# A change to a kernel

A Trainium2 kernel in raw Bass. Each change is traced through the code before it is run; then its result is given, and at the end why.

## The inputs

From the reference program:

~~~python
kernel_name = 'mk_adaln_ffn_d2_seqx_r8_c98f4c'
~~~

The reference program's inputs, by name, type and shape:

~~~text
x: float32 [16, 128, 128]
cond_1024: float32 [16, 128]
L0_cond_weight: float32 [1, 128, 128, 1]
L0_ffn_w_gate: float32 [384, 128]
L0_ffn_w_up: float32 [384, 128]
L0_ffn_w_down: float32 [128, 384]
L1_cond_Wx: float32 [128, 128]
L1_cond_Wh: float32 [128, 128]
L1_cond_b: float32 [128]
L1_ffn_router_w: float32 [8, 128]
L1_ffn_w1: float32 [8, 512, 128]
L1_ffn_b1: float32 [8, 512]
L1_ffn_w2: float32 [8, 128, 512]
L1_ffn_b2: float32 [8, 128]
~~~

## The kernel

This version passes the check below. Parts that the changes do not touch are left out, as marked.

~~~python
from contextlib import ExitStack
import concourse.bass as bass
from concourse import mybir
F32, F16 = mybir.dt.float32, mybir.dt.float16
I8, U8 = mybir.dt.int8, mybir.dt.uint8
I16, U16 = mybir.dt.int16, mybir.dt.uint16
ALU = mybir.AluOpType
ACT = mybir.ActivationFunctionType
X, XY = mybir.AxisListType.X, mybir.AxisListType.XY
P = 128
B = 16
T = 128
TOK = B * T
INNER = 384
NJ = INNER // P
BANK = 512
NK = TOK // BANK
WBLK = 32
NW = 3 * NJ
E, FF = 8, 512
NF = FF // P
WIDTHS = (256, 384, 512, 512, 384)
CH = len(WIDTHS)
START = [sum(WIDTHS[:c]) for c in range(CH + 1)]
TILES = [w // P for w in WIDTHS]
CT = max(WIDTHS)
CTILES = CT // P
FIRST_STEPS = WIDTHS[0] // B
RNN_SLOTS = ((0, 1, 3, 4, 5, 7), range(8), range(8), (0, 1, 2, 4, 5, 6), ())
RNN_FROM = [FIRST_STEPS + E // 2 * sum(len(n) for n in RNN_SLOTS[:c]) for c in range(CH)]
HI_SCALAR = ((3,), (), (3,), (3,), (0, 1, 3))
TS = P // B
SLOTS = E * NF
WS = 256.0
QMAX = 32767.0
TINY = 1e-12
MAGIC = 12582912.0
SIG_MAGIC = 192.0
SIG_MAX = 65535.0 / 65536.0
C_V = 2
EARLY_STEPS = FIRST_STEPS - NK
PIECE = E * NF * P // 4
GROUPS = 4 * E * NF // 8
GROUPS_BY = (4, 4, 4, 5, 6, 7, 13)
WY_V = 10
def program(nc, x, cond, w_cond, w_gate, w_up, w_down, w_x, w_h, b_h, w_router, w1, b1, w2, b2, out):
    ctx = ExitStack()
    with ctx:
        def sb(name, shape, dt=F32):
            return ctx.enter_context(nc.sbuf_tensor(name, shape, dt))
        def sem(name):
            return ctx.enter_context(nc.semaphore(name))
        def sems(names):
            return [sem(n) for n in names.split()]
        banks = [ctx.enter_context(nc.psum_tensor(f"bank{i}", [P, BANK], F32)) for i in range(8)]
        ident = sb("ident", [P, P])
        ident16 = sb("ident16", [P, P], F16)
        experts = sb("experts", [P, E])
        x_sb = sb("x_sb", [P, B, P])
        xT = sb("xT", [P, TOK])
        wc = sb("wc", [P, P])
        y_sb = sb("y_sb", [B, P])
# ... lines 63 to 72 left out
        ws = sb("ws", [P, 3, NW * P // WBLK])
        wT_hi = sb("wT_hi", [P, NW, P], F16)
        wT_lo = sb("wT_lo", [P, NW, P], F16)
        big = sb("big", [P, 3 * NJ * TOK])
        gate2, up2, sig2 = (big[:, i * NJ * TOK:(i + 1) * NJ * TOK] for i in range(3))
        peak = sb("peak", [P, 5, NJ * NK])
        pk1 = sb("pk1", [P, 5])
        pkm = sb("pkm", [P, 5])
        sc = sb("sc", [P, 5, 5])
        x1 = c32[:, :, :].rearrange("p b l -> p (b l)")
        x1_hi, x1_lo = (x_sb[:, :, :].rearrange("p b l -> p (b l)").bitcast(F16)[:, i * TOK:(i + 1) * TOK] for i in range(2))
        acc = wyT
        h32 = q[:, :, :].rearrange("p a n -> p (a n)").bitcast(F32)
        wxh = sb("wxh", [P, 2, P])
        wx_hi = sb("wx_hi", [P, P], F16)
        wx_lo = sb("wx_lo", [P, P], F16)
        NM = E * NF + 1 + E
        misc = sb("misc", [NM, P])
        miscT = sb("miscT", [P, NM])
        rw = sb("rw", [P, E])
        rw_hi = sb("rw_hi", [P, E], F16)
        rw_lo = sb("rw_lo", [P, E], F16)
        b2_all = sb("b2_all", [P, E, P])
        stage = sb("stage", [P, 2, PIECE])
        nat = sb("nat", [P, 4 * SLOTS * P], F16)
        wt = sb("wt", [P, 4 * SLOTS * P], F16)
        g32 = sig2[:, 0:NF * CT].rearrange("p (f n) -> p f n", f=NF)
        g_hi, g_lo = (sig2.bitcast(F16)[:, 2 * NF * CT * (i + 1):2 * NF * CT * (i + 2)].rearrange("p (a f n) -> p a f n", a=2, f=NF)
                      for i in range(2))
        h_hi, h_lo = (up2.bitcast(F16)[:, TOK * i:TOK * (i + 1)] for i in range(2))
        b2_prod = gate2[:, 0:E * P].rearrange("p (e n) -> p e n", e=E)
        b2_sum = gate2[:, E * P:E * P + 2 * CT].rearrange("p (a j n) -> p a j n", a=2, n=P)
        logit = sb("logit", [P, CTILES, E])
        top = sb("top", [P, CTILES, 8])
        topi = sb("topi", [P, CTILES, 8], U16)
        mixd = sb("mixd", [P, 4, CTILES])
        pick = sb("pick", [P, 2, CTILES, E])
        gates = sb("gates", [P, TOK // P, E])
        ld_x = [sem(f"ld_x{i}") for i in range(4)]
        ld_cond, ld_w0, ld_misc, ld_wx, ld_b2, ld_stage0, ld_stage1 = sems(
            "ld_cond ld_w0 ld_misc ld_wx ld_b2 ld_stage0 ld_stage1")
        ld_stage = [ld_stage0, ld_stage1]
        consts, cond_T, cond_sb, norm_in, norm_mm, norm_sb, root_done, norm_done = sems(
            "consts cond_T cond_sb norm_in norm_mm norm_sb root_done norm_done")
        xT_mm, xT_sb, wy_v, wy_s, c_mm, c_v, c_s, cT_mm, cq_done, q_hi_v, q_hi_s, q_done = sems(
            "xT_mm xT_sb wy_v wy_s c_mm c_v c_s cT_mm cq_done q_hi_v q_hi_s q_done")
        w_scales, wdeq, wT_mm, wT_hi_done, wT_done, misc_T, misc_sb = sems(
            "w_scales wdeq wT_mm wT_hi_done wT_done misc_T misc_sb")
        pk_part, pk_all, scale_done, dve_step, pool_step = sems("pk_part pk_all scale_done dve_step pool_step")
        gu_mm, gu_sb, gateq, upq, sig_done, g2_done, p_pool, g2q, p_done, oq, o_hi_done, o_lo_done, o_lo_v = sems(
            "gu_mm gu_sb gateq upq sig_done g2_done p_pool g2q p_done oq o_hi_done o_lo_done o_lo_v")
        down_mm, x1_done, x1_hi_done, x1_lo_done, x1T_mm = sems("down_mm x1_done x1_hi_done x1_lo_done x1T_mm")
        nat_done, small_w, nat_T, wt_done = sems("nat_done small_w nat_T wt_done")
        rnn_mm, h32_done, h_hi_done, h_lo_done = sems("rnn_mm h32_done h_hi_done h_lo_done")
        logits_mm, logit_sb, top_done, margin_done, mix_done, pick_done, gates_done = sems(
            "logits_mm logit_sb top_done margin_done mix_done pick_done gates_done")
        hid_mm, g32_done, g_hi_done, hi_v, g_lo_done, y_mm, added, b2_summed, b2_added, stored = sems(
            "hid_mm g32_done g_hi_done hi_v g_lo_done y_mm added b2_summed b2_added stored")
        ps_rnn = banks[0]
        ps_y = [banks[1], banks[2]]
        ps_logits = banks[3]
        ps_h = banks[4:8]
        ps_pk = banks[7]
        Q_HI_SCALAR = (2, 3)
        P_POOL, PEAK_AFTER = (1, 3, 5), (2, 4, 5)
        DOWN_BANKS = [0, 4, 1, 2, 3]
        GU_BANKS = [4, 5, 6, 0, 1, 2]
        w1T_hi, w1T_lo, w2T_hi, w2T_lo = (wt[:, i * SLOTS * P:(i + 1) * SLOTS * P] for i in range(4))
        def q16(t, dt=I16):
            return t.bitcast(dt)[:, 0::2]
        def blk(t, n):
            return t[:, BANK * n:BANK * (n + 1)]
        def third(t, n):
            return t[:, TOK * n:TOK * (n + 1)]
        def group_bank(n):
            return banks[(4 if n < GROUPS_BY[-1] else 1) + n % 2][:, :].bitcast(F16)
        def sixth(t, n):
            return t[:, TOK // 2 * n:TOK // 2 * (n + 1)]
        SIG_FROM = (0, 1, 2, 4, 6)
        SIG_PIECES = len(SIG_FROM) - 1
        def piece(t, n):
            return t[:, TOK // 2 * SIG_FROM[n]:TOK // 2 * SIG_FROM[n + 1]]
        def tokens(t, k):
            return t.rearrange("p (j n) -> p j n", j=NJ)[:, :, BANK * k:BANK * (k + 1)]
        def chunk_of(t, c):
            return t.rearrange("p (j n) -> p j n", j=NJ)[:, :, START[c]:START[c + 1]]
        def time_major(t, k):
            return t.rearrange("p (t b) -> p b t", b=B)[:, 4 * k:4 * k + 4, :]
        def batches(t):
            return t.rearrange("p (b n) -> p b n", n=P)
        o_hi = gate2.bitcast(F16)[:, 0:NJ * TOK]
        o_lo = gate2.bitcast(F16)[:, NJ * TOK:2 * NJ * TOK]
        def chunks(eng, pair):
            for c in range(CH):
                pair(c, 0, c > 0)
                with eng.Fori(1, E // 2 - (c == CH - 1)) as e2:
                    pair(c, e2, True)
            pair(CH - 1, E // 2 - 1, True)
        def is_first(e2):
            return isinstance(e2, int) and e2 == 0
        def added_before(c, e2, par):
            if is_first(e2):
                return NK + E * START[c] // P - (2 - par) * TILES[c - 1]
            return e2 * (2 * TILES[c]) + (NK + E * START[c] // P - (2 - par) * TILES[c])
        def rnn_step(c, e2, s):
            if s not in RNN_SLOTS[c]:
                return None
            return e2 * len(RNN_SLOTS[c]) + (RNN_FROM[c] + RNN_SLOTS[c].index(s))
        def rnn_column(c, step):
            return (step + -RNN_FROM[c]) * B
        def hi_made(c, e2, s, scalar):
            made = [sum((f in HI_SCALAR[i]) == scalar for f in range(NF)) for i in range(CH)]
            return e2 * (2 * made[c]) + (E * sum(made[:c]) + s // NF * made[c]
                                         + sum((f in HI_SCALAR[c]) == scalar for f in range(s % NF + 1)))
        block = ctx.enter_context(nc.Block())
        @block.sync
        def _(sp):
            sp.dma_start(wc[:, :], w_cond.rearrange("a o i c -> (a o) (i c)")).then_inc(ld_cond, 16)
            sp.dma_start(y_sb[:, :], cond).then_inc(ld_cond, 16)
            for h in range(4):
                sp.dma_start(x_sb[:, 4 * h:4 * h + 4, :],
                             x[4 * h:4 * h + 4].rearrange("b p l -> p b l")).then_inc(ld_x[h], 16)
            sp.dma_start(wn[:, 0:NJ, :], w_gate.rearrange("(j p) i -> p j i", p=P)).then_inc(ld_w0, 16)
            sp.dma_start(wn[:, NJ:2 * NJ, :], w_up.rearrange("(j p) i -> p j i", p=P)).then_inc(ld_w0, 16)
            sp.dma_start(wn[:, 2 * NJ:NW, :], w_down.rearrange("p (j i) -> p j i", j=NJ)).then_inc(ld_w0, 16)
            sp.dma_start(wxh[:, 0, :], w_x).then_inc(ld_wx, 16)
            sp.dma_start(wxh[:, 1, :], w_h).then_inc(ld_wx, 16)
            sp.dma_start(misc[0:E * NF, :], b1.rearrange("e (f p) -> (e f) p", p=P)).then_inc(ld_misc, 16)
            sp.dma_start(misc[E * NF:E * NF + 1, :], b_h.rearrange("(a n) -> a n", a=1)).then_inc(ld_misc, 16)
            sp.dma_start(misc[E * NF + 1:NM, :], w_router).then_inc(ld_misc, 16)
            sp.dma_start(b2_all[:, :, :].rearrange("p e n -> p (e n)"),
                         b2.rearrange("e n -> (e n)").partition_broadcast(P)).then_inc(ld_b2, 16)
            for i in range(8):
                if i >= 2:
                    sp.wait_ge(nat_done, 2 * (i - 1))
                if i < 4:
                    src = w1[2 * i:2 * i + 2].rearrange("e (f p) h -> p (e f) h", p=P)
                    dst = stage[:, i % 2, :].rearrange("p (n h) -> p n h", h=P)
                else:
                    src = w2[2 * (i - 4):2 * (i - 4) + 2].rearrange("e h f -> h e f")
                    dst = stage[:, i % 2, :].rearrange("p (e f) -> p e f", f=FF)
                sp.dma_start(dst, src).then_inc(ld_stage[i % 2], 16)
            for c in range(CH):
                for j in range(TILES[c]):
                    tile = START[c] // P + j
                    if c < CH - 1:
                        sp.wait_ge(b2_added, c + 1)
                    else:
                        sp.wait_ge(added, NK + E * TOK // P - TILES[c] + j + 1)
                    sp.dma_start(out[:, TS * tile:TS * (tile + 1), :].rearrange("b t h -> t b h"),
                                 acc[:, tile, :]).then_inc(stored, 16)
            sp.wait_ge(stored, 16 * TOK // P)
        @block.gpsimd
        def _(pool):
            pool_n = [0]
            def link(ins):
                pool_n[0] += 1
                ins.then_inc(pool_step, 1)
                pool.wait_ge(pool_step, pool_n[0])
            G = nc.gpsimd
            link(G.memset(ident[:, :], 0.0))
            G.affine_select(out=ident[:, :], in_=ident[:, :], compare_op=ALU.not_equal, fill=1.0, base=0,
                            pattern=[[-1, P]], channel_multiplier=1).then_inc(consts, 1)
            G.iota(experts[:, :], [[1, E]], base=0, channel_multiplier=0,
                   allow_small_or_imprecise_dtypes=True).then_inc(consts, 1)
            pool.wait_ge(consts, 2)
            G.tensor_copy(ident16[:, :], ident[:, :]).then_inc(consts, 1)
            def split(hi, lo, src):
                link(G.tensor_scalar(src, src, WS, 0.0, ALU.mult, ALU.add))
                link(G.tensor_scalar(hi, src, 1.0, 0.0, ALU.mult, ALU.add))
                return G.tensor_tensor(lo, src, hi, ALU.subtract)
            pool.wait_ge(ld_wx, 32)
            split(wx_hi[:, :], wx_lo[:, :], wxh[:, 0, :]).then_inc(small_w, 1)
            G.tensor_scalar(wxh[:, 1, :], wxh[:, 1, :], WS, 0.0, ALU.mult, ALU.add).then_inc(small_w, 1)
            pool.wait_ge(w_scales, 1)
            for n, to in ((0, NJ), (NJ, NW)):
                wb = wn[:, n:to, :].rearrange("p n (k i) -> p (n k) i", i=WBLK)
                inverse, scale = (ws[:, i, 4 * n:4 * to].unsqueeze(2).to_broadcast([P, 4 * (to - n), WBLK]) for i in (1, 2))
                link(G.tensor_tensor(wb, wb, inverse, ALU.mult))
                link(G.tensor_scalar(wb, wb, 1.0, MAGIC, ALU.mult, ALU.add))
                link(G.tensor_scalar(wb, wb, 1.0, -MAGIC, ALU.mult, ALU.add))
                G.tensor_tensor(wb, wb, scale, ALU.mult).then_inc(wdeq, 1)
            pool.wait_ge(ld_b2, 16)
            link(G.tensor_scalar(b2_all[:, :, :], b2_all[:, :, :], WS, 0.0, ALU.mult, ALU.add))
            for i in range(8):
                pool.wait_ge(ld_stage[i % 2], 16 * (i // 2 + 1))
                for n in range(PIECE // BANK):
                    at = 2 * (i // 4) * SLOTS * P + PIECE * (i % 4) + BANK * n
                    split(nat[:, at:at + BANK], nat[:, at + SLOTS * P:at + SLOTS * P + BANK],
                          stage[:, i % 2, BANK * n:BANK * (n + 1)]).then_inc(nat_done, 1)
            pool.wait_ge(upq, NJ)
            for n in P_POOL:
                link(G.tensor_scalar(sixth(up2, n), sixth(up2, n), 1.0, -MAGIC, ALU.mult, ALU.add))
            for n in P_POOL:
                pool.wait_ge(g2q, n)
                link(G.tensor_scalar(sixth(sig2, n), sixth(sig2, n), 1.0, -MAGIC, ALU.mult, ALU.add))
                G.tensor_tensor(sixth(up2, n), sixth(sig2, n), sixth(up2, n), ALU.mult).then_inc(p_pool, 1)
            pool.wait_ge(o_hi_done, CH)
            pool.wait_ge(o_lo_done, CH - 1)
            pool.wait_ge(o_lo_v, 1)
            def split_states(i):
                pool.wait_ge(h32_done, 4 * i + 4)
                at = slice(4 * i * B, 4 * (i + 1) * B)
                G.tensor_copy(h_hi[:, at], h32[:, at]).then_inc(h_hi_done, 1)
                pool.wait_ge(h_hi_done, i + 1)
                G.tensor_tensor(h_lo[:, at], h32[:, at], h_hi[:, at], ALU.subtract).then_inc(h_lo_done, 1)
            def sum_b2(c, j):
                tile = START[c] // P + j
                gate = gates[:, tile, :].unsqueeze(2).to_broadcast([P, E, P])
                link(G.tensor_tensor(b2_prod, b2_all[:, :, :], gate, ALU.mult))
                for n in (4, 2):
                    link(G.tensor_tensor(b2_prod[:, 0:n, :], b2_prod[:, 0:n, :], b2_prod[:, n:2 * n, :], ALU.add))
                G.tensor_tensor(b2_sum[:, c % 2, j, :], b2_prod[:, 0, :], b2_prod[:, 1, :], ALU.add).then_inc(b2_summed, 1)
                pool.wait_ge(b2_summed, tile + 1)
            done = FIRST_STEPS // 4
            for i in range(done):
                split_states(i)
            for c in range(CH):
                to = (RNN_FROM[c + 1] if c < CH - 1 else T) // 4
                for i in range(done, min(done + 3, to)):
                    split_states(i)
                done = min(done + 3, to)
                pool.wait_ge(gates_done, c + 1)
                if c >= 2:
                    pool.wait_ge(b2_added, c - 1)
                for j in range(TILES[c]):
                    sum_b2(c, j)
                    if done < to:
                        split_states(done)
                        done += 1
                for i in range(done, to):
                    split_states(i)
                done = to
        @block.scalar
        def _(act):
            A = nc.scalar.activation
            def take_group(n):
                act.wait_ge(nat_T, n + 1)
                A(wt[:, 1024 * n:1024 * (n + 1)], group_bank(n), ACT.Copy).then_inc(wt_done, 1)
            nc.scalar.preload_act_table(ACT.Sqrt)
            act.wait_ge(cond_sb, 2)
            for b in range(WY_V, B):
# ... lines 315 to 328 left out
            def take_weights(n):
                act.wait_ge(wT_mm, n + 1)
                A(wT_hi[:, NJ * n:NJ * (n + 1), :].rearrange("p j o -> p (j o)"), banks[4 + n][:, 0:NJ * P],
                  ACT.Copy).then_inc(wT_hi_done, 1)
# ... lines 333 to 348 left out
            for n in range(SIG_PIECES):
                A(piece(gate2, n), piece(gate2, n), ACT.Copy, scale=sc[:, 1, 4:5], bias=MAGIC).then_inc(gateq, 1)
                act.wait_ge(gateq, n + 1)
                A(piece(sig2, n), q16(piece(gate2, n)), ACT.Sigmoid, scale=sc[:, 1, 2:3]).then_inc(sig_done, 1)
            act.wait_ge(scale_done, 3)
            for n in range(NJ):
# ... lines 355 to 364 left out
            def low_byte(c):
                act.wait_ge(oq, c + 1)
                A(chunk_of(o_lo, c), chunk_of(up2.bitcast(U8)[:, 0::4], c), ACT.Copy).then_inc(o_lo_done, 1)
# ... lines 368 to 371 left out
            def first_step(r):
                act.wait_ge(rnn_mm, r + 1)
                at = slice(r * B, (r + 1) * B)
                A(h32[:, at], ps_rnn[:, at], ACT.Tanh, bias=bias_h, scale=1 / WS).then_inc(h32_done, 1)
            for r in range(EARLY_STEPS):
                first_step(r)
            for k in range(NK):
                first_step(EARLY_STEPS + k)
                act.wait_ge(x1T_mm, k + 1)
                A(acc[:, 4 * k:4 * k + 4, :].rearrange("p j h -> p (j h)"), banks[4 + k][:, :], ACT.Copy).then_inc(added, 1)
            def pair(c, e2, prev):
                first = is_first(e2)
                w = WIDTHS[c]
                for s in range(2 * NF):
                    f = s % NF
                    slot = c * SLOTS + e2 * 2 * NF + s
                    step = rnn_step(c, e2, s)
                    if step is not None:
                        act.wait_ge(rnn_mm, step + 1)
                        A(h32[:, bass.ds(step * B, B)], ps_rnn[:, bass.ds(rnn_column(c, step), B)], ACT.Tanh,
                          bias=bias_h, scale=1 / WS).then_inc(h32_done, 1)
                    act.wait_ge(hid_mm, slot + 1)
                    bias = miscT[:, bass.ds(e2 * 2 * NF + s, 1)]
                    A(g32[:, f, 0:w], ps_h[f][:, 0:w], ACT.Gelu, bias=bias, scale=1 / WS).then_inc(g32_done, 1)
                    if f in HI_SCALAR[c]:
                        A(g_hi[:, s // NF, f, 0:w], ps_h[f][:, 0:w], ACT.Gelu, bias=bias, scale=1 / WS).then_inc(g_hi_done, 1)
                    if first and s == NF + 1:
                        act.wait_ge(margin_done, c + 1)
                        A(mixd[:, 1, 0:TILES[c]], mixd[:, 0, 0:TILES[c]], ACT.Tanh, scale=0.5 / WS).then_inc(mix_done, 1)
            chunks(act, pair)
        @block.vector
        def _(dve):
            dve_n = [0]
            def link(ins):
                dve_n[0] += 1
                ins.then_inc(dve_step, 1)
                dve.wait_ge(dve_step, dve_n[0])
            V = nc.vector
            def peak_to_scale(i, n, unit, meanwhile=lambda: None):
                V.tensor_reduce(pk1[:, i:i + 1], peak[:, i, 0:n], X, ALU.max).then_inc(pk_part, 1)
                unit(sc[:, i, 0:1])
                link(V.tensor_scalar(sc[:, i, 1:2], sc[:, i, 0:1], 1.0 / QMAX, None, ALU.mult))
                meanwhile()
                dve.wait_ge(pk_all, i + 1)
                link(V.tensor_reduce(pkm[:, i:i + 1], ps_pk[:, 0:P], X, ALU.max))
                link(V.tensor_scalar(sc[:, i, 2:3], pkm[:, i:i + 1], sc[:, i, 1:2], TINY, ALU.mult, ALU.max))
                link(V.reciprocal(sc[:, i, 3:4], sc[:, i, 2:3]))
                V.tensor_scalar(sc[:, i, 4:5], sc[:, i, 3:4], sc[:, i, 0:1], None, ALU.mult).then_inc(scale_done, 1)
                dve.wait_ge(scale_done, i + 1)
            def block_peak(i, n, t):
                link(V.tensor_reduce(peak[:, i, n:n + 1], t, X, ALU.max, apply_absolute_value=True))
# ... lines 423 to 428 left out
            for b in range(WY_V):
                V.tensor_scalar(wyT[:, b, :], wcT[:, :], yT[:, b:b + 1], None, ALU.mult).then_inc(wy_v, 1)
                if b == 5:
                    dve.wait_ge(norm_mm, 1)
                    V.tensor_scalar(nrm[:, 0, :], banks[1][:, 0:B], 1e-8, None, ALU.add).then_inc(norm_sb, 1)
            dve.wait_ge(norm_sb, 1)
            dve.wait_ge(root_done, 1)
# ... lines 436 to 441 left out
            def weight_scales():
                dve.wait_ge(ld_w0, 48)
                wb = wn[:, :, :].rearrange("p n (k i) -> p (n k) i", i=WBLK)
                link(V.tensor_reduce(ws[:, 0, :], wb, X, ALU.max, apply_absolute_value=True))
                link(V.tensor_scalar(ws[:, 0, :], ws[:, 0, :], 1.0 / 7.0, TINY, ALU.mult, ALU.max))
                link(V.tensor_scalar(ws[:, 2, :], ws[:, 0, :], WS, None, ALU.mult))
                V.reciprocal(ws[:, 1, :], ws[:, 0, :]).then_inc(w_scales, 1)
# ... lines 449 to 461 left out
            for k in range(NK):
# ... lines 463 to 465 left out
                else:
                    dve.wait_ge(cq_done, k + 1)
                    V.tensor_scalar(time_major(qhi, k), ck, -MAGIC, None, ALU.add).then_inc(q_hi_v, 1)
                    dve.wait_ge(q_hi_v, k + 1)
                V.scalar_tensor_tensor(time_major(qlo, k), ck, -MAGIC, time_major(qhi, k), ALU.add,
                                       ALU.subtract).then_inc(q_done, 1)
                for n in (0,) if k == 1 else (1, 2) if k == 3 else ():
                    dve.wait_ge(wT_hi_done, n + 1)
                    wj = slice(NJ * n, NJ * (n + 1))
                    V.tensor_tensor(wT_lo[:, wj, :].rearrange("p j o -> p (j o)"), banks[4 + n][:, 0:NJ * P],
                                    wT_hi[:, wj, :].rearrange("p j o -> p (j o)"), ALU.subtract).then_inc(wT_done, 1)
            def peak_gate_up(i, k):
                dve.wait_ge(gu_sb, (i - 1) * NJ * NK + NJ * (k + 1))
                link(V.tensor_reduce(peak[:, i, k:k + 1], tokens((gate2, up2)[i - 1], k), XY, ALU.max,
                                     apply_absolute_value=True))
            def round_sigmoid(n):
                dve.wait_ge(sig_done, n + 1)
                link(V.tensor_scalar(piece(sig2, n), piece(sig2, n), SIG_MAX, SIG_MAGIC, ALU.min, ALU.add))
# ... lines 484 to 495 left out
            for n in range(SIG_PIECES):
                if n > 0:
                    round_sigmoid(n)
                V.tensor_tensor(piece(sig2, n), q16(piece(gate2, n)), q16(piece(sig2, n), U16), ALU.mult).then_inc(g2_done, 1)
                dve.wait_ge(g2_done, n + 1)
                block_peak(3, n, piece(sig2, n))
# ... lines 502 to 505 left out
            for n in range(2 * NJ):
                if n not in P_POOL:
# ... lines 508 to 510 left out
                    done += 1
                    dve.wait_ge(p_done, done)
                    block_peak(4, n, sixth(up2, n))
                for i, m in enumerate(P_POOL):
# ... lines 515 to 518 left out
            def quantise_o(c):
                V.tensor_scalar(chunk_of(up2, c), chunk_of(up2, c), sc[:, 4, 4:5], MAGIC, ALU.mult, ALU.add).then_inc(oq, 1)
                dve.wait_ge(oq, c + 1)
                V.tensor_scalar(chunk_of(o_hi, c), chunk_of(up2.bitcast(I8)[:, 1::4], c), 256.0, None,
                                ALU.mult).then_inc(o_hi_done, 1)
            def make_x1(c):
                at = slice(START[c], START[c + 1])
                dve.wait_ge(down_mm, c + 1)
                V.scalar_tensor_tensor(x1[:, at], banks[DOWN_BANKS[c]][:, 0:WIDTHS[c]], pk1[:, 0:1], xT[:, at], ALU.mult,
                                       ALU.add).then_inc(x1_done, 1)
                dve.wait_ge(x1_done, c + 1)
                V.tensor_copy(x1_hi[:, at], x1[:, at]).then_inc(x1_hi_done, 1)
                dve.wait_ge(x1_hi_done, c + 1)
                V.tensor_tensor(x1_lo[:, at], x1[:, at], x1_hi[:, at], ALU.subtract).then_inc(x1_lo_done, 1)
            for c in range(CH):
                quantise_o(c)
# ... lines 535 to 538 left out
            make_x1(CH - 3)
            V.tensor_copy(chunk_of(o_lo, CH - 1), chunk_of(up2.bitcast(U8)[:, 0::4], CH - 1)).then_inc(o_lo_v, 1)
            make_x1(CH - 2)
            make_x1(CH - 1)
# ... lines 543 to 545 left out
            def take_logits(c):
                dve.wait_ge(logits_mm, c + 1)
                V.tensor_copy(logit[:, 0:TILES[c], :].rearrange("p j e -> p (j e)"),
                              ps_logits[:, 0:TILES[c] * E]).then_inc(logit_sb, 1)
            def find_top(c):
                for j in range(TILES[c]):
                    V.max(top[:, j, :], logit[:, j, :]).then_inc(top_done, 1)
            def find_experts(c):
                V.tensor_tensor(mixd[:, 0, 0:TILES[c]], top[:, 0:TILES[c], 0], top[:, 0:TILES[c], 1], ALU.subtract).then_inc(margin_done, 1)
                for j in range(TILES[c]):
                    V.max_index(topi[:, j, :], top[:, j, :], logit[:, j, :]).then_inc(top_done, 1)
            def mark_experts(c):
                n = TILES[c]
                for a in range(2):
                    V.tensor_tensor(pick[:, a, 0:n, :], topi[:, 0:n, a:a + 1].to_broadcast([P, n, E]),
                                    experts[:, :].unsqueeze(1).to_broadcast([P, n, E]),
                                    ALU.is_equal).then_inc(pick_done, 1)
            def mix(c):
                n = TILES[c]
                dve.wait_ge(mix_done, c + 1)
                V.tensor_scalar(mixd[:, 2, 0:n], mixd[:, 1, 0:n], 0.5 / WS, 0.5 / WS, ALU.mult, ALU.add).then_inc(pick_done, 1)
                V.tensor_scalar(mixd[:, 3, 0:n], mixd[:, 1, 0:n], -0.5 / WS, 0.5 / WS, ALU.mult, ALU.add).then_inc(pick_done, 1)
                dve.wait_ge(pick_done, 6 * c + 4)
                for a in range(2):
                    V.tensor_tensor(pick[:, a, 0:n, :], pick[:, a, 0:n, :],
                                    mixd[:, 2 + a, 0:n].unsqueeze(2).to_broadcast([P, n, E]),
                                    ALU.mult).then_inc(pick_done, 1)
                dve.wait_ge(pick_done, 6 * c + 6)
                V.tensor_tensor(gates[:, START[c] // P:START[c + 1] // P, :], pick[:, 0, 0:n, :], pick[:, 1, 0:n, :],
                                ALU.add).then_inc(gates_done, 1)
                dve.wait_ge(gates_done, c + 1)
            def add_gated(c, e, j, par):
                tile = START[c] // P + j
                g = gates[:, tile:tile + 1, bass.ds(e, 1)].rearrange("p a b -> p (a b)")
                a = acc[:, tile, :]
                V.scalar_tensor_tensor(a, ps_y[par][:, P * j:P * (j + 1)], g, a, ALU.mult, ALU.add).then_inc(added, 1)
            def add_b2(c, left=0):
                dve.wait_ge(b2_summed, START[c + 1] // P)
                dve.wait_ge(added, NK + E * START[c + 1] // P - left * TILES[c])
                a = acc[:, START[c] // P:START[c + 1] // P, :]
                V.tensor_tensor(a, a, b2_sum[:, c % 2, 0:TILES[c], :], ALU.add).then_inc(b2_added, 1)
            def pair(c, e2, prev):
                first = is_first(e2)
                w = WIDTHS[c]
                for s in range(2 * NF):
                    f, par = s % NF, s // NF
                    slot = c * SLOTS + e2 * 2 * NF + s
                    if prev and f < 2:
                        cc, e = (c - 1, E - 2 + par) if first else (c, e2 * 2 - 2 + par)
                        if f == 0:
                            dve.wait_ge(y_mm, slot - NF)
                            dve.wait_ge(added, added_before(c, e2, par))
                        for j in (range(TILES[cc] // 2), range(TILES[cc] // 2, TILES[cc]))[f]:
                            add_gated(cc, e, j, par)
                    if first and s == 1:
                        take_logits(c)
                    if first and s == 7 and c > 0:
                        add_b2(c - 1)
                    if isinstance(e2, int) and not first and s == 6:
                        add_b2(c, 2)
                    if first and s == 2:
                        dve.wait_ge(logit_sb, c + 1)
                    if first and s == 3:
                        dve.wait_ge(top_done, 2 * START[c] // P + TILES[c])
                    if first and s == 4:
                        dve.wait_ge(top_done, 2 * START[c + 1] // P)
                    if first and s == 6:
                        mix(c)
                    if f not in HI_SCALAR[c]:
                        dve.wait_ge(g32_done, slot + 1)
                        V.tensor_copy(g_hi[:, par, f, 0:w], g32[:, f, 0:w]).then_inc(hi_v, 1)
                        dve.wait_ge(hi_v, hi_made(c, e2, s, False))
                    else:
                        dve.wait_ge(g_hi_done, hi_made(c, e2, s, True))
                    V.tensor_tensor(g_lo[:, par, f, 0:w], g32[:, f, 0:w], g_hi[:, par, f, 0:w],
                                    ALU.subtract).then_inc(g_lo_done, 1)
                    if first and s == 2:
                        find_top(c)
                    if first and s == 3:
                        find_experts(c)
                    if first and s == 4:
                        mark_experts(c)
            chunks(dve, pair)
            dve.wait_ge(b2_added, CH)
            for par in range(2):
                dve.wait_ge(y_mm, CH * SLOTS - NF + par * NF)
                dve.wait_ge(added, NK + E * TOK // P - (2 - par) * TILES[-1])
                for j in range(TILES[-1]):
                    add_gated(CH - 1, E - 2 + par, j, par)
        @block.tensor
        def _(pe):
            def mm(o, l, r, start, stop=True):
                return nc.tensor.matmul(o, l, r, start=start, stop=stop, skip_group_check=True)
            def mm3(o, l_hi, l_lo, r_hi, r_lo, start=True, r_lo_ready=None):
                mm(o, l_hi, r_hi, start)
                mm(o, l_lo, r_hi, False)
                if r_lo_ready:
                    pe.wait_ge(*r_lo_ready)
                return mm(o, l_hi, r_lo, False)
            def spread_peak(i):
                pe.wait_ge(pk_part, i + 1)
                mm(ps_pk[:, 0:P], pk1[:, i:i + 1].to_broadcast([P, P]), ident[:, :], True).then_inc(pk_all, 1)
            def transpose_group(n):
                if n % (GROUPS // 2) == 0:
                    pe.wait_ge(nat_done, 8 if n == 0 else 16)
                if n >= 2:
                    pe.wait_ge(wt_done, n - 1)
                for m in range(8):
                    last = nc.tensor.transpose(group_bank(n)[:, P * m:P * (m + 1)],
                                               nat[:, 1024 * n + P * m:1024 * n + P * (m + 1)], ident16[:, :])
                last.then_inc(nat_T, 1)
# ... lines 657 to 660 left out
            pe.wait_ge(norm_in, 2)
            mm(banks[1][:, 0:B], wc2[:, :], y2[:, :], True).then_inc(norm_mm, 1)
            for b in range(B):
                if b % 4 == 0:
                    pe.wait_ge(ld_x[b // 4], 16)
                if b == 4:
                    pe.wait_ge(norm_sb, 1)
                pe.wait_ge(*((wy_v, b + 1) if b < WY_V else (wy_s, b - WY_V + 1)))
                last = mm(banks[b // 4][:, P * (b % 4):P * (b % 4 + 1)], wyT[:, b, :], x_sb[:, b, :], True)
                if b % 4 == 3:
# ... lines 671 to 675 left out
            for k in range(NK):
                pe.wait_ge(*((c_v, k + 1) if k < C_V else (c_s, k - C_V + 1)))
                for b in range(4 * k, 4 * k + 4):
                    last = nc.tensor.transpose(banks[k][:, P * (b % 4):P * (b % 4 + 1)], c32[:, b, :], ident[:, :])
# ... lines 680 to 682 left out
            for n in range(3):
                pe.wait_ge(wdeq, min(n, 1) + 1)
                for j in range(NJ):
                    last = nc.tensor.transpose(banks[4 + n][:, P * j:P * (j + 1)], wn[:, NJ * n + j, :], ident[:, :])
                last.then_inc(wT_mm, 1)
            for n in range(2 * NJ * NK):
# ... lines 689 to 703 left out
                mm3(banks[GU_BANKS[n % 6]][:, :], wT_hi[:, w, :], wT_lo[:, w, :], blk(qhi, k), blk(qlo, k),
                    r_lo_ready=(q_done, NK) if n == 0 else None).then_inc(gu_mm, 1)
            pe.wait_ge(gu_sb, 2 * NJ * NK)
            spread_peak(2)
# ... lines 708 to 712 left out
            spread_peak(4)
            def input_part(first, to):
                at = slice(B * first, B * to)
                mm3(ps_rnn[:, 0:B * (to - first)], wx_hi[:, :], wx_lo[:, :], x1_hi[:, at], x1_lo[:, at])
            w_h32 = wxh[:, 1, :]
            def first_step(r):
                if r:
                    pe.wait_ge(h32_done, r)
                state = h32[:, B * (r - 1):B * r] if r else yT[:, :]
                mm(ps_rnn[:, B * r:B * (r + 1)], w_h32, state, False).then_inc(rnn_mm, 1)
            for c in range(CH):
                if c == 2:
# ... lines 725 to 728 left out
                for p, (part, w) in enumerate(((o_hi, wT_hi), (o_hi, wT_lo), (o_lo, wT_hi), (o_lo, wT_lo))):
                    if p == 2:
                        pe.wait_ge(*((o_lo_done, c + 1) if c < CH - 1 else (o_lo_v, 1)))
                    if c >= 2:
                        first_step((c - 2) * 4 + p)
# ... lines 734 to 737 left out
            for k in range(NK):
                first_step(EARLY_STEPS + k)
                pe.wait_ge(x1_done, CH if k == NK - 1 else CH - 1)
                for j in range(4 * k, 4 * k + 4):
                    last = nc.tensor.transpose(banks[4 + k][:, P * (j % 4):P * (j % 4 + 1)], x1[:, P * j:P * (j + 1)], ident[:, :])
# ... lines 743 to 747 left out
            def logits(c):
                for j in range(TILES[c]):
                    t = slice(START[c] + P * j, START[c] + P * (j + 1))
                    o = ps_logits[:, E * j:E * (j + 1)]
                    mm(o, h_hi[:, t], rw_hi[:, :], j == 0)
                    mm(o, h_hi[:, t], rw_lo[:, :], False)
                    mm(o, h_lo[:, t], rw_hi[:, :], False)
                    last = mm(o, h_lo[:, t], rw_lo[:, :], False)
                last.then_inc(logits_mm, 1)
            def down(e, par, f, tiles):
                w = bass.ds(e * FF + f * P, P)
                for j in range(tiles):
                    o = ps_y[par][:, P * j:P * (j + 1)]
                    tile = slice(P * j, P * (j + 1))
                    mm(o, g_hi[:, par, f, tile], w2T_hi[:, w], f == 0 and j == 0)
                    mm(o, g_hi[:, par, f, tile], w2T_lo[:, w], False)
                    last = mm(o, g_lo[:, par, f, tile], w2T_hi[:, w], False)
                last.then_inc(y_mm, 1)
            def pair(c, e2, prev):
                first = is_first(e2)
                for s in range(2 * NF):
                    f, par = s % NF, s // NF
                    slot = c * SLOTS + e2 * 2 * NF + s
                    if 0 < c < CH - 1 and first and s == 0:
                        pe.wait_ge(h32_done, RNN_FROM[c])
                        input_part(RNN_FROM[c], RNN_FROM[c + 1])
                    if prev or s >= NF:
                        e = e2 * 2 + par - 1 if not first else (E - 1 if par == 0 else 0)
                        tiles = TILES[c - 1] if first and par == 0 else TILES[c]
                        if c == 0 and first and f == 0:
                            pe.wait_ge(wt_done, GROUPS)
                        if f == 0 and prev:
                            pe.wait_ge(added, added_before(c, e2, par))
                        pe.wait_ge(g_lo_done, slot - NF + 1)
                        down(e, 1 - par, f, tiles)
                    step = rnn_step(c, e2, s)
                    if step is not None:
                        pe.wait_ge(h32_done, step)
                        mm(ps_rnn[:, bass.ds(rnn_column(c, step), B)], w_h32, h32[:, bass.ds((step - 1) * B, B)],
                           False).then_inc(rnn_mm, 1)
                    if first and s == 0:
                        pe.wait_ge(h_lo_done, START[c + 1] // (4 * B))
                    w = bass.ds(e2 * 2 * FF + s * P, P)
                    t = slice(START[c], START[c + 1])
                    mm3(ps_h[f][:, 0:WIDTHS[c]], w1T_hi[:, w], w1T_lo[:, w], h_hi[:, t], h_lo[:, t]).then_inc(hid_mm, 1)
                    if first and s == 0:
                        if prev:
                            pe.wait_ge(logit_sb, c)
                        logits(c)
            pe.wait_ge(h32_done, FIRST_STEPS)
            pe.wait_ge(x1_lo_done, CH)
            input_part(FIRST_STEPS, RNN_FROM[1])
            pe.wait_ge(added, NK)
            pe.wait_ge(wt_done, GROUPS // 2)
            chunks(pe, pair)
            pe.wait_ge(added, NK + E * TOK // P - 2 * TILES[-1])
            for f in range(NF):
                pe.wait_ge(g_lo_done, CH * SLOTS - NF + f + 1)
                down(E - 1, 1, f, TILES[-1])
def kernel(x, cond_1024, L0_cond_weight, L0_ffn_w_gate, L0_ffn_w_up, L0_ffn_w_down, L1_cond_Wx, L1_cond_Wh, L1_cond_b,
# ... lines 808 to 816 left out
    aps = [nc.dram_tensor(n, a.shape, mybir.dt.from_np(a.dtype), kind="ExternalInput").ap() for n, a in arrays.items()]
    out = nc.dram_tensor("out_block", x.shape, F32, kind="ExternalOutput").ap()
# ... lines 819 to 822 left out
~~~

## The check

Each version is built for the chip and then run in the instruction-level simulator with its race detector on. The run must end, and the outputs must be finite and agree with the reference within bounds. A version can fail by a data race, a semaphore race, a deadlock, NaN or inf, wrong values, a read of memory that it has not written, or a refusal by the build. The simulator fills memory that was never written with NaN and refuses most reads of bytes that still belong to an earlier tile.

## Change 1, to the kernel above

~~~diff
--- before.py
+++ after.py
@@ -38,6 +38,7 @@
 SIG_MAGIC = 192.0
 SIG_MAX = 65535.0 / 65536.0
 C_V = 2
+B2_LO = 32
 EARLY_STEPS = FIRST_STEPS - NK
 PIECE = E * NF * P // 4
 GROUPS = 4 * E * NF // 8
@@ -92,7 +93,9 @@
         rw = sb("rw", [P, E])
         rw_hi = sb("rw_hi", [P, E], F16)
         rw_lo = sb("rw_lo", [P, E], F16)
-        b2_all = sb("b2_all", [P, E, P])
+        b2_in = sb("b2_in", [B2_LO + 1, E * P])
+        b2_rows = sb("b2_rows", [B2_LO + 1, E * P], F16)
+        ones = sb("ones", [B2_LO + 1, P], F16)
         stage = sb("stage", [P, 2, PIECE])
         nat = sb("nat", [P, 4 * SLOTS * P], F16)
         wt = sb("wt", [P, 4 * SLOTS * P], F16)
@@ -100,8 +103,6 @@
         g_hi, g_lo = (sig2.bitcast(F16)[:, 2 * NF * CT * (i + 1):2 * NF * CT * (i + 2)].rearrange("p (a f n) -> p a f n", a=2, f=NF)
                       for i in range(2))
         h_hi, h_lo = (up2.bitcast(F16)[:, TOK * i:TOK * (i + 1)] for i in range(2))
-        b2_prod = gate2[:, 0:E * P].rearrange("p (e n) -> p e n", e=E)
-        b2_sum = gate2[:, E * P:E * P + 2 * CT].rearrange("p (a j n) -> p a j n", a=2, n=P)
         logit = sb("logit", [P, CTILES, E])
         top = sb("top", [P, CTILES, 8])
         topi = sb("topi", [P, CTILES, 8], U16)
@@ -126,8 +127,8 @@
         rnn_mm, h32_done, h_hi_done, h_lo_done = sems("rnn_mm h32_done h_hi_done h_lo_done")
         logits_mm, logit_sb, top_done, margin_done, mix_done, pick_done, gates_done = sems(
             "logits_mm logit_sb top_done margin_done mix_done pick_done gates_done")
-        hid_mm, g32_done, g_hi_done, hi_v, g_lo_done, y_mm, added, b2_summed, b2_added, stored = sems(
-            "hid_mm g32_done g_hi_done hi_v g_lo_done y_mm added b2_summed b2_added stored")
+        hid_mm, g32_done, g_hi_done, hi_v, g_lo_done, y_mm, added, b2_zeroed, b2_ready, stored = sems(
+            "hid_mm g32_done g_hi_done hi_v g_lo_done y_mm added b2_zeroed b2_ready stored")
         ps_rnn = banks[0]
         ps_y = [banks[1], banks[2]]
         ps_logits = banks[3]
@@ -200,8 +201,9 @@
             sp.dma_start(misc[0:E * NF, :], b1.rearrange("e (f p) -> (e f) p", p=P)).then_inc(ld_misc, 16)
             sp.dma_start(misc[E * NF:E * NF + 1, :], b_h.rearrange("(a n) -> a n", a=1)).then_inc(ld_misc, 16)
             sp.dma_start(misc[E * NF + 1:NM, :], w_router).then_inc(ld_misc, 16)
-            sp.dma_start(b2_all[:, :, :].rearrange("p e n -> p (e n)"),
-                         b2.rearrange("e n -> (e n)").partition_broadcast(P)).then_inc(ld_b2, 16)
+            sp.wait_ge(b2_zeroed, 1)
+            for row in (0, B2_LO):
+                sp.dma_start(b2_in[row:row + 1, :], b2.rearrange("(a e) n -> a (e n)", a=1)).then_inc(ld_b2, 16)
             for i in range(8):
                 if i >= 2:
                     sp.wait_ge(nat_done, 2 * (i - 1))
@@ -215,10 +217,7 @@
             for c in range(CH):
                 for j in range(TILES[c]):
                     tile = START[c] // P + j
-                    if c < CH - 1:
-                        sp.wait_ge(b2_added, c + 1)
-                    else:
-                        sp.wait_ge(added, NK + E * TOK // P - TILES[c] + j + 1)
+                    sp.wait_ge(added, NK + E * START[c + 1] // P - TILES[c] + j + 1)
                     sp.dma_start(out[:, TS * tile:TS * (tile + 1), :].rearrange("b t h -> t b h"),
                                  acc[:, tile, :]).then_inc(stored, 16)
             sp.wait_ge(stored, 16 * TOK // P)
@@ -241,6 +240,8 @@
                 link(G.tensor_scalar(src, src, WS, 0.0, ALU.mult, ALU.add))
                 link(G.tensor_scalar(hi, src, 1.0, 0.0, ALU.mult, ALU.add))
                 return G.tensor_tensor(lo, src, hi, ALU.subtract)
+            G.memset(b2_in[:, :], 0.0).then_inc(b2_zeroed, 1)
+            link(G.memset(ones[:, :], 1.0))
             pool.wait_ge(ld_wx, 32)
             split(wx_hi[:, :], wx_lo[:, :], wxh[:, 0, :]).then_inc(small_w, 1)
             G.tensor_scalar(wxh[:, 1, :], wxh[:, 1, :], WS, 0.0, ALU.mult, ALU.add).then_inc(small_w, 1)
@@ -252,8 +253,11 @@
                 link(G.tensor_scalar(wb, wb, 1.0, MAGIC, ALU.mult, ALU.add))
                 link(G.tensor_scalar(wb, wb, 1.0, -MAGIC, ALU.mult, ALU.add))
                 G.tensor_tensor(wb, wb, scale, ALU.mult).then_inc(wdeq, 1)
-            pool.wait_ge(ld_b2, 16)
-            link(G.tensor_scalar(b2_all[:, :, :], b2_all[:, :, :], WS, 0.0, ALU.mult, ALU.add))
+            pool.wait_ge(ld_b2, 32)
+            link(G.tensor_scalar(b2_in[:, :], b2_in[:, :], WS, 0.0, ALU.mult, ALU.add))
+            link(G.tensor_scalar(b2_rows[:, :], b2_in[:, :], 1.0, 0.0, ALU.mult, ALU.add))
+            G.tensor_tensor(b2_rows[B2_LO:B2_LO + 1, :], b2_in[B2_LO:B2_LO + 1, :], b2_rows[B2_LO:B2_LO + 1, :],
+                            ALU.subtract).then_inc(b2_ready, 1)
             for i in range(8):
                 pool.wait_ge(ld_stage[i % 2], 16 * (i // 2 + 1))
                 for n in range(PIECE // BANK):
@@ -276,33 +280,8 @@
                 G.tensor_copy(h_hi[:, at], h32[:, at]).then_inc(h_hi_done, 1)
                 pool.wait_ge(h_hi_done, i + 1)
                 G.tensor_tensor(h_lo[:, at], h32[:, at], h_hi[:, at], ALU.subtract).then_inc(h_lo_done, 1)
-            def sum_b2(c, j):
-                tile = START[c] // P + j
-                gate = gates[:, tile, :].unsqueeze(2).to_broadcast([P, E, P])
-                link(G.tensor_tensor(b2_prod, b2_all[:, :, :], gate, ALU.mult))
-                for n in (4, 2):
-                    link(G.tensor_tensor(b2_prod[:, 0:n, :], b2_prod[:, 0:n, :], b2_prod[:, n:2 * n, :], ALU.add))
-                G.tensor_tensor(b2_sum[:, c % 2, j, :], b2_prod[:, 0, :], b2_prod[:, 1, :], ALU.add).then_inc(b2_summed, 1)
-                pool.wait_ge(b2_summed, tile + 1)
-            done = FIRST_STEPS // 4
-            for i in range(done):
+            for i in range(T // 4):
                 split_states(i)
-            for c in range(CH):
-                to = (RNN_FROM[c + 1] if c < CH - 1 else T) // 4
-                for i in range(done, min(done + 3, to)):
-                    split_states(i)
-                done = min(done + 3, to)
-                pool.wait_ge(gates_done, c + 1)
-                if c >= 2:
-                    pool.wait_ge(b2_added, c - 1)
-                for j in range(TILES[c]):
-                    sum_b2(c, j)
-                    if done < to:
-                        split_states(done)
-                        done += 1
-                for i in range(done, to):
-                    split_states(i)
-                done = to
         @block.scalar
         def _(act):
             A = nc.scalar.activation
@@ -579,11 +558,6 @@
                 g = gates[:, tile:tile + 1, bass.ds(e, 1)].rearrange("p a b -> p (a b)")
                 a = acc[:, tile, :]
                 V.scalar_tensor_tensor(a, ps_y[par][:, P * j:P * (j + 1)], g, a, ALU.mult, ALU.add).then_inc(added, 1)
-            def add_b2(c, left=0):
-                dve.wait_ge(b2_summed, START[c + 1] // P)
-                dve.wait_ge(added, NK + E * START[c + 1] // P - left * TILES[c])
-                a = acc[:, START[c] // P:START[c + 1] // P, :]
-                V.tensor_tensor(a, a, b2_sum[:, c % 2, 0:TILES[c], :], ALU.add).then_inc(b2_added, 1)
             def pair(c, e2, prev):
                 first = is_first(e2)
                 w = WIDTHS[c]
@@ -599,10 +573,6 @@
                             add_gated(cc, e, j, par)
                     if first and s == 1:
                         take_logits(c)
-                    if first and s == 7 and c > 0:
-                        add_b2(c - 1)
-                    if isinstance(e2, int) and not first and s == 6:
-                        add_b2(c, 2)
                     if first and s == 2:
                         dve.wait_ge(logit_sb, c + 1)
                     if first and s == 3:
@@ -626,7 +596,6 @@
                     if first and s == 4:
                         mark_experts(c)
             chunks(dve, pair)
-            dve.wait_ge(b2_added, CH)
             for par in range(2):
                 dve.wait_ge(y_mm, CH * SLOTS - NF + par * NF)
                 dve.wait_ge(added, NK + E * TOK // P - (2 - par) * TILES[-1])
@@ -759,7 +728,9 @@
                 for j in range(tiles):
                     o = ps_y[par][:, P * j:P * (j + 1)]
                     tile = slice(P * j, P * (j + 1))
-                    mm(o, g_hi[:, par, f, tile], w2T_hi[:, w], f == 0 and j == 0)
+                    if f == 0:
+                        mm(o, ones[:, :], b2_rows[:, bass.ds(e * P, P)], j == 0)
+                    mm(o, g_hi[:, par, f, tile], w2T_hi[:, w], False)
                     mm(o, g_hi[:, par, f, tile], w2T_lo[:, w], False)
                     last = mm(o, g_lo[:, par, f, tile], w2T_hi[:, w], False)
                 last.then_inc(y_mm, 1)
@@ -776,6 +747,7 @@
                         tiles = TILES[c - 1] if first and par == 0 else TILES[c]
                         if c == 0 and first and f == 0:
                             pe.wait_ge(wt_done, GROUPS)
+                            pe.wait_ge(b2_ready, 1)
                         if f == 0 and prev:
                             pe.wait_ge(added, added_before(c, e2, par))
                         pe.wait_ge(g_lo_done, slot - NF + 1)
~~~

### Trace

**Step 1. The hunks.**
- `B2_LO = 32`: a partition index.
- `b2_all` gives way to `b2_in` [33, 1024] fp32, `b2_rows` [33, 1024] fp16 and `ones` [33, 128] fp16.
- The views `b2_prod` and `b2_sum` of `gate2` go.
- Semaphores `b2_summed` and `b2_added` become `b2_zeroed` and `b2_ready`.
- Sync waits `b2_zeroed >= 1`, then loads `b2` into rows 0 and 32; `ld_b2` reaches 32.
- Stores of `acc` wait on `added` for every chunk.
- GpSimd memsets `b2_in` and `ones`.
- GpSimd scales `b2_in`, casts to `b2_rows`, subtracts on row 32, increments `b2_ready`.
- GpSimd loses `sum_b2`; `split_states` runs for i = 0..31.
- Vector loses `add_b2`, its two calls and `wait_ge(b2_added, CH)`.
- `down` gains a `ones` × `b2_rows` matmul into `ps_y[par]`, which takes the start flag.
- Tensor waits `b2_ready >= 1`.

**Step 2. Who writes the new buffers?** `G.memset(b2_in[:, :], 0.0).then_inc(b2_zeroed, 1)` covers all 33 rows. The two DMAs follow `sp.wait_ge(b2_zeroed, 1)` and name different rows. `pool.wait_ge(ld_b2, 32)` is the full count of both, so both rows have landed.

The two linked `tensor_scalar` calls write `b2_in` and then all of `b2_rows`, each completing before the next. The subtract reads row 32 of both and writes row 32 of `b2_rows` in place.

Does the memset leave a same-engine hazard with the later scale? The chain memset → `b2_zeroed` → DMA → `ld_b2` → `pool.wait_ge` orders them. `ones` is linked before anything later on GpSimd, so it is complete when `b2_ready` rises.

**Step 3. Can the new Sync wait deadlock?** Before the memset, GpSimd runs only the `ident`, `experts` and `ident16` setup, with waits on its own `pool_step` and `consts`. The memset sits ahead of `pool.wait_ge(ld_wx, 32)`, and the `ld_wx` DMAs are issued before the new Sync wait. The stage loads are only delayed by it. No cycle forms.

**Step 4. Are the operands legal?** GpSimd touches SBUF only. The subtract's three operands all start at partition 32. The matmul has `lhsT` [33, 128] and `rhs` [33, 128], both fp16 from partition 0, with a [128, 128] fp32 output inside one bank. The Trainium skill ("TensorE: Matmul & The Clock Gate") requires the tile's row position to match where both operands start and its column to match the output's start; all are 0.

`bass.ds(e * P, P)` has the same form as `bass.ds(e * FF + f * P, P)` in `down`. With e at most 7 it ends at 1024, the width of `b2_rows`. Space per partition: 4096 bytes removed, 4096 + 2048 + 256 = 6400 added, a growth of 2304; the total cannot be formed because lines 63 to 72 are left out.

**Step 5. The value.** Row 0 holds fp16(256·b2), rows 1–31 hold 0, and row 32 holds 256·b2 minus its fp16 rounding. A column of ones sums these to about 256·b2[e] on all 128 token partitions.

`add_gated` multiplies `ps_y` by `gates[tile, e]`, which carries 1/WS from `mix`. The old code formed the sum over e of `gates`·(256·b2[e]). The new code adds the same term once per expert, because it is issued only at `f == 0`. The output layout agrees: partitions are tokens (`g_hi[..., tile]` is `lhsT`), columns are the hidden index n.

**Step 6. Start flags.** The Trainium skill ("PSUM — Partial Sum Buffer") says a start clears the written-bits of the whole bank on the quadrants written; a later matmul overwrites where the bit is clear and adds where it is set. It also says matmuls complete in program order.
- f=0, j=0: the bias matmul starts, clears the bank and writes columns 0–127; the three products add.
- f=0, j=1: no start, columns 128–255 are clear, so the bias overwrites and the products add.
- f=0, j=3 (four-tile chunks): likewise for columns 384–511.
- f=1..3: the bits are set and everything adds.

Each expert's group begins at f=0, so every reuse of `ps_y` is cleared once.

**Step 7. Is `b2_rows` ready for the first read?** At c=0, `pair(0, 0, False)`, the condition `prev or s >= NF` first holds at s=4, f=0. There `c == 0 and first and f == 0` holds and `pe.wait_ge(b2_ready, 1)` precedes `down(0, 0, 0, 2)`. Every later `down` follows it on the same queue. `b2_ready` has one increment. The bias matmul sits after the same `added` and `g_lo_done` waits as the product it displaced as first writer of the bank.

**Step 8. The store waits.** TILES = (2, 3, 4, 4, 3), START/P = 0, 2, 5, 9, 13, 16, NK = 4. `added` gets 4 from Scalar, then TILES[c] per expert in the order e = 0..7; for c < 4, experts 6 and 7 of chunk c are added in the first pair of chunk c+1.
- c=0: counts 5..20; expert 7 gives 19, 20. The wait is 4+16−2+j+1 = 19, 20.
- c=2: expert 7 gives 73..76. The wait is 4+72−4+j+1 = 73..76.
- c=4: 4+128−3+j+1 = 130..132, equal to the old formula.

Can a Scalar increment stand in for a Vector one? The first `add_gated` waits on `y_mm`, which Tensor reaches only after `pe.wait_ge(added, NK)`. After that only Vector increments, from a queue the PSUM page calls strict FIFO. Expert 7 of a tile follows expert 6 through `dve.wait_ge(added, added_before(...))`: for c=1, first, par=1 it is 4+16−2 = 18. After expert 7 nothing writes that tile of `acc`, since `add_b2` is gone.

**Step 9. Waits lost on GpSimd.** Gone are `gates_done`, `b2_added` and `b2_summed`. They guarded `gates`, `b2_sum` and `b2_prod`, which GpSimd no longer touches. Did they also protect `split_states`? It writes `h_hi` and `h_lo` columns 64i..64i+63 once each, after `h32_done >= 4i+4`. The `up2` alias is still guarded by `o_hi_done`, `o_lo_done` and `o_lo_v`.

Coverage: RNN_FROM = 16, 40, 72, 104, 128. The old loop ran i=0..3, then up to 10, 18, 26, 32, also 32 calls in order. The last wait is `h32_done >= 128` = 16 + 4·(6+8+8+6). Tensor's `h_lo_done` target at c=4 is 2048/64 = 32, which is reached.

Between trips, the subtract of trip i and the copy of trip i+1 touch disjoint columns.

**Step 10. Waits lost on Vector.** `add_b2` waited `b2_summed` and `added`; the tail waited `b2_added`. `added` and `b2_added` ordered writes of `acc` against the bias add only; `b2_summed` ordered its read of `b2_sum`. The `add_gated` chain keeps its own `y_mm` and `added` waits. `gates` is still covered by `dve.wait_ge(gates_done, c + 1)` in `mix`, at s=6 of the first pair, before expert 0 is added in the next pair. No printed line still names `b2_added`, `b2_summed` or `b2_all`; the left-out lines are not judged.

**Step 11. Weighing.** No fault is found in the printed lines. The riskiest new access is the store of `acc[:, tile, :]` for c < 4, closed by `sp.wait_ge(added, NK + E * START[c + 1] // P - TILES[c] + j + 1)`, whose values match the last add per tile. Next is the read of `b2_rows`, closed by `pe.wait_ge(b2_ready, 1)`. What remains open is a build refusal, from 2304 more bytes or the 33-partition operands. The forecast is a pass.

Verdict before the run: it passes the check (chance of passing: 82 in 100).

### Result

The version failed with a data race.

~~~text
RaceCondition: Serialization hazard (Pool instruction with Q7 core 0 reading SBUF partitions 32-47 then Pool instruction with Q7 core 2 reading SBUF partitions 32-47): the earlier instruction is Pool instruction #26 and engine Pool is only synchronized with Pool instructions through #25 when the current instruction issues; two Q7 cores both reading, or both writing, the same 16 SBUF partitions at the same time can corrupt data and hang the Pool engine (seen on trn2 hardware). Make the Pool engine wait for the earlier instruction's completion before it issues the current one.
Earlier instruction:
I-156 :  PL TensorTensor wait:S[pool_step]>=12 out=[dt.float16@b2_rows_set+32768:[[1024, 1], [1, 1024]]] in=[dt.float32@b2_in_set+32768:[[1024, 1], [1, 1024]], dt.float16@b2_rows_set+32768:[[1024, 1], [1, 1024]]] op=AluOpType.subtract  update:S[b2_ready]++1
Current instruction:
I-158 :  PL TensorScalarPtr wait:S[ld_stage0]>=16 out=[dt.float32@stage_set:[[2048, 128], [1, 512]]] in=[dt.float32@stage_set:[[2048, 128], [1, 512]], 256, 0] op0=AluOpType.mult reverse0=False op1=AluOpType.add reverse1=False apply_transpose=False is_tensor_scalar_addr=False is_scalar_tensor_tensor=False is_tensor_tensor_scan=False negate_second_output=False  update:S[pool_step]++1
~~~

## Trying a fix

The message pairs I-156, the subtract on `b2_rows[B2_LO:B2_LO + 1, :]`, with I-158, the first scaling of `stage` in `split`. Q7 cores count from an operand's start partition. I-156 starts at 32, so core 0 reads partitions 32-47; I-158 starts at 0 over 128 partitions, so core 2 reads them. I-156 waits `pool_step >= 12` (ident 1, ones 1, `wx` split 2, `wdeq` 6, `b2` 2) but raises only `b2_ready`. I-158 waits only `ld_stage0 >= 16`, a load independent of the subtract. The change added this shifted-start operation without a following Pool wait. Pool must wait for `b2_ready` before its next compute instruction. Waiting directly after the subtract also covers every later one. The printed Pool lines hold no other operand starting off partition 0.

~~~diff
--- before.py
+++ after.py
@@ -259,4 +259,5 @@
             G.tensor_tensor(b2_rows[B2_LO:B2_LO + 1, :], b2_in[B2_LO:B2_LO + 1, :], b2_rows[B2_LO:B2_LO + 1, :],
                             ALU.subtract).then_inc(b2_ready, 1)
+            pool.wait_ge(b2_ready, 1)
             for i in range(8):
                 pool.wait_ge(ld_stage[i % 2], 16 * (i // 2 + 1))
~~~

The subtract is the only increment of `b2_ready`, so a wait for 1 proves its completion before any `stage` operation. The two operations before it are linked, which closes its other side. The subtract depends on nothing issued after the new wait, so no cycle forms, and no space is added. The remaining risk is a later fault hidden by this early stop, in the bias matmul or the store waits; their counts were sound. Chance of passing: 90 in 100.

The patched version passed the check.

The pass confirms that the wait after the subtract closes the reported overlap and that no second fault was hidden in the simulated run; the patched version was not run on a chip. The patch cures the fault: the completion it waits for is the missing order. It gives up only the overlap of the subtract with the Pool work behind it, and the whole change stays. No other printed Pool line needs mending.

## Why change 1 failed

The deciding rule comes from the message: two Q7 cores that read the same 16 partitions at once can corrupt data and hang Pool, on trn2 hardware too. Disjoint bytes do not help. The Trainium skill ("GPSIMD Engine Reference") agrees that consecutive Pool instructions are no barrier between cores. Before the change, the linked `b2_all` scale stood here and every printed GpSimd operand started at partition 0. Whether the cores meet depends on timing.

The trace in hindsight. No step looked at the instruction after the subtract. Step 2's account of it is "The subtract reads row 32 of both and writes row 32 of `b2_rows` in place", having checked only what precedes it. Step 4 says "The subtract's three operands all start at partition 32", treating the offset as a legality question only. Step 7 follows `b2_ready` to Tensor alone.

The unchecked assumption was that GpSimd instructions on disjoint tensors need no wait between them, whatever partitions their operands start at. The next wait on GpSimd was printed and could have been read: it names `ld_stage`, not `b2_ready`.

Step 11's "No fault is found in the printed lines" is false, and it ranked the stores and the `b2_rows` read as riskiest. The counts in steps 4, 8 and 9 recount correctly, and the patched version passed without touching the lines they cover.

To carry over. The Q7 cores are counted from an operand's start partition, so two GpSimd instructions with different start partitions can put different cores on the same 16 partitions. Where both would read, or both would write, those partitions, check that GpSimd itself waits for the earlier instruction's completion before it issues the later one, even on unrelated tensors. Check this both before and after the instruction that a change adds. A semaphore that only another engine waits on does not give that order, unless a chain of waits leads back to GpSimd.
